# A change to a kernel

A Trainium2 kernel in raw Bass. Each change is traced through the code before it is run; then its result is given, and at the end why.

## The inputs

The reference program's inputs, by name, type and shape:

~~~text
L0_attn_x: float32 [16, 256, 256]
L0_attn_W_in: float32 [9248, 256]
L0_attn_conv_w: float32 [512, 1, 4]
L0_attn_conv_b: float32 [512]
L0_attn_A_log: float32 [32]
L0_attn_D_param: float32 [512]
L0_attn_dt_bias: float32 [32]
L0_attn_W_out: float32 [256, 512]
L0_ffn_gate_w: float32 [8, 256]
L0_ffn_w_up: float32 [704, 256]
L0_ffn_w_gate: float32 [704, 256]
L0_ffn_w_down: float32 [256, 704]
L0_ffn_up_A: float32 [8, 16, 256]
L0_ffn_up_B: float32 [8, 704, 16]
L0_ffn_gate_A: float32 [8, 16, 256]
L0_ffn_gate_B: float32 [8, 704, 16]
L0_ffn_down_A: float32 [8, 16, 704]
L0_ffn_down_B: float32 [8, 256, 16]
~~~

## The kernel

This version passes the check below. Parts that the changes do not touch are left out, as marked.

~~~python
import math
from contextlib import ExitStack
import concourse.bass as bass
from concourse import mybir
F32 = mybir.dt.float32
F32R = mybir.dt.float32r
ACT = mybir.ActivationFunctionType
ALU = mybir.AluOpType
AX_X = mybir.AxisListType.X
P = 128
SEQS, SEQ, DM = 16, 256, 256
TOK = SEQS * SEQ
TILES = TOK // P
KT = DM // P
H, HD, N = 32, 16, 128
DI = H * HD
CT = DI // P
TAPS = 4
GH = 4
GROUPS = H // GH
GCH = GH * HD
PH = 2
PCH = PH * HD
CPS = SEQ // P
BLK = 512
NBLK = TOK // BLK
TPB = BLK // P
E, R = 8, 16
HID = 704
HT = (HID + P - 1) // P
HP = HT * P
FULL = HID // P
LAST = HID - FULL * P
EPS = 1e-5
LORA_ALPHA = 2.0
NEG = -1.0e30
def f32(ap):
    return ap.bitcast(F32)
class Scope:
# ... lines 40 to 42 left out
    def sb(self, name, shape, dt=F32):
        return self.ctx.enter_context(self.nc.sbuf_tensor(f"{self.stage}_{name}", shape, dt))
    def bank(self, name):
        return self.ctx.enter_context(self.nc.psum_tensor(f"{self.stage}_{name}", [P, 512], F32))
    def sem(self, name):
        made = self.nc.alloc_semaphore(f"{self.stage}_{name}")
        self.over.append(made)
        return made
def three_passes(pe, out, wh, wl, xh, xl, start, stop, skip=False):
    pe.matmul(out, wh, xh, start=start, stop=False, skip_group_check=skip)
    pe.matmul(out, wh, xl, start=False, stop=False, skip_group_check=skip)
    return pe.matmul(out, wl, xh, start=False, stop=stop, skip_group_check=skip)
def at_least(eng, sem, value):
    if not isinstance(value, int) or value > 0:
        eng.wait_ge(sem, value)
def finish_moments(v, st, mean, rstd, stats_done, step, var_ready, root_done, rstd_done):
# ... lines 59 to 63 left out
    v.scalar_tensor_tensor(rstd[:], rstd[:], 0.25, rstd[:], ALU.mult, ALU.mult).then_inc(step, 1)
    v.tensor_tensor(st[:, :, 0], st[:, :, 2], st[:, :, 5], ALU.add).then_inc(step, 1)
    v.wait_ge(step, 5)
    v.scalar_tensor_tensor(rstd[:], st[:, :, 0], 1.0 / DM, rstd[:], ALU.mult, ALU.add).then_inc(step, 1)
    v.wait_ge(step, 6)
    v.tensor_scalar(rstd[:], rstd[:], EPS, None, ALU.add).then_inc(var_ready, 1)
    v.wait_ge(root_done, 1)
    v.reciprocal(rstd[:], rstd[:]).then_inc(rstd_done, 1)
    v.wait_ge(rstd_done, 1)
def stage_heads(nc, d, keep):
# ... lines 74 to 79 stand in the diff
        VSTEP = 2 * PCH + HD
        LW = SEQ + P
        ncumT = sc.sb("cumT", [P, TILES, H])
# ... lines 83 to 85 left out
        w_h = [sc.sb(f"w_h{j}", [P, KT, 2 * N], F32R) for j in range(GH)]
        w_l = [sc.sb(f"w_l{j}", [P, KT, 2 * N], F32R) for j in range(GH)]
        bc = [sc.sb(f"bc{k}", [P, 2, 2, BLK], F32R) for k in range(2)]
        with ExitStack() as later:
            sl = Scope(nc, later, "hd")
            cum = [sl.sb("cum0", [P, GH, BLK])]
# ... lines 92 to 101 left out
        with ExitStack() as later:
# ... lines 103 to 106 left out
            wgate = Weights(sl, "gate", [
# ... lines 108 to 111 left out
        with ExitStack() as later:
# ... lines 113 to 116 left out
            yst = [sl.sb(f"yst{k}", [PCH, BLK]) for k in range(4)]
# ... lines 118 to 126 left out
        st = sc.sb("st", [P, TILES, 6])
        PAD = TAPS - 1
        vbuf = [sc.sb(f"vbuf{k}", [P, PAD + SEQ]) for k in range(2)]
        shift = sc.sb("shift", [P, TILES])
        taps = sc.sb("taps", [P, CT, TAPS])
        conv_b = sc.sb("conv_b", [P, CT])
# ... lines 133 to 142 stand in the diff
        PB = 2
        x_in = [sc.sem(f"x_in{c}") for c in range(8)]
        stats_done, step, var_ready, root_done, rstd_done, norm_ready = (
            sc.sem(n) for n in ("stats_done", "step", "var_ready", "root_done", "rstd_done", "norm_ready"))
        small_in, pad_ready = sc.sem("small_in"), sc.sem("pad_ready")
        xn0_ready, xn1_ready, tr_done, xhi_done, xlo_done = (
            sc.sem(n) for n in ("xn0_ready", "xn1_ready", "tr_done", "xhi_done", "xlo_done"))
        v_done, acc_done, vbuf_done, dt_done, dt_evac, conv_step, pconv_step, silu_done = (
            sc.sem(n) for n in ("v_done", "acc_done", "vbuf_done", "dt_done", "dt_evac", "conv_step",
# ... lines 152 to 157 left out
        az_done, ex_done, ln_done, sp_done, ld_done, cum_done, cumtr_done, cumT_done = (
# ... lines 159 to 161 left out
        const_in, zeroed = sc.sem("const_in"), sc.sem("zeroed")
# ... lines 163 to 166 left out
        y_out = [sc.sem(f"y_out{k}") for k in range(4)]
# ... lines 168 to 170 left out
        p_done, bh_done, bl_done, c_done = (sc.sem(n) for n in ("p_done", "bh_done", "bl_done", "c_done"))
        mt_done, mh_done, ml_done, pv_done, ylo_done, yhi_done, y_evac = (
            sc.sem(n) for n in ("mt_done", "mh_done", "ml_done", "pv_done", "ylo_done", "yhi_done", "y_evac"))
# ... lines 174 to 178 left out
        PARTS = (slice(0, CUT), slice(CUT, TILES))
        SLOTS = SEQS + 1
        MIDSLOT = 10
# ... lines 182 to 187 stand in the diff
        def chunk(c):
            return slice(c * W, (c + 1) * W)
        def place(t):
            i = t // GH
            return i, i // NBLK, i % NBLK, t % GH
# ... lines 193 to 197 left out
        def _(sp):
# ... lines 199 to 223 left out
            def load(i):
# ... lines 225 to 234 left out
                for s in range(2):
                    sp.dma_start(vst[k][:, CPS * s:CPS * (s + 1), :],
                                 d["val"][2 * q + s, :, :, g * GCH:(g + 1) * GCH]).then_inc(v_in[k], 16)
            def load_vT(i):
                g, q, k = i // NBLK, i % NBLK, i % 2
                at_least(sp, yhi_done, 2 * (i - 1))
# ... lines 241 to 252 stand in the diff
                             (a_log, "a_log")):
                sp.dma_start(dst[:], d[src]).then_inc(small_in, 16)
# ... lines 255 to 295 left out
        def _(pool):
# ... lines 297 to 325 left out
            def diag(k, part):
                row = GH * VSTEP
# ... lines 328 to 372 left out
        def _(pe):
# ... lines 374 to 455 left out
            def value(t, s, c, low):
                i, g, q, j = place(t)
                bank = ps_y[t // PH % 2]
# ... lines 459 to 502 left out
            def values(t):
# ... lines 504 to 506 left out
                for s in range(2):
                    for c in range(CPS):
# ... lines 509 to 514 stand in the diff
                if t == 0:
                    pe.wait_ge(cumT_done, CPS)
# ... lines 517 to 519 left out
                if t in (4, 10, 15):
                    c = (4, 10, 15).index(t) + 1
# ... lines 522 to 531 stand in the diff
                act.wait_ge(var_ready, part + 1)
                act.activation(rstd[:, PARTS[part]], rstd[:, PARTS[part]], ACT.Sqrt).then_inc(root_done, 1)
            def normalise(s):
                t = s * CPS
                act.wait_ge(norm_ready, 1 if t < CUT else 2)
                at_least(act, tr_done, s - 1)
                act.activation(xn[s % 2][:, 0, :], x_sb[:, t, :], ACT.Identity, bias=shift[:, t:t + 1],
                               scale=rstd[:, t:t + 1]).then_inc(xn0_ready, 1)
# ... lines 540 to 549 left out
            def step_sizes(n):
                act.wait_ge(dt_done, n + 1)
                rows = slice(H * (n % 2), H * (n % 2 + 1))
# ... lines 553 to 628 left out
            for t in range(UNITS + 1):
                if t < UNITS:
# ... lines 631 to 637 left out
                    act.activation(bc[t % 2][:, 0, 1, :], ps_p[(2 * t + 1) % PB][:], ACT.Copy).then_inc(bh_done, 1)
# ... lines 639 to 641 left out
                        exponential(0)
                    if t in (2, 3):
# ... lines 644 to 649 stand in the diff
                        act.wait_ge(mt_done, 2 * (t - 1) + s + 1)
                        act.activation(m_h[(t - 1) % 2][:, s, :], ps_c[s][:, 0:LW], ACT.Copy).then_inc(mh_done, 1)
# ... lines 652 to 656 left out
                if t == 7:
                    for c in range(2, CH):
                        decay_ln(c)
                if t in (8, 12):
                    decay_scale(t // 4)
# ... lines 662 to 668 stand in the diff
                for t in range(first, end):
                    if t % 4 == 0:
                        v.wait_ge(x_in[t // 4], 16)
                    v.bn_stats(st[:, t, :], x_sb[:, t, :]).then_inc(stats_done, 1)
            def finish_moments(part):
# ... lines 674 to 676 left out
                v.tensor_tensor(m, t[:, :, 1], t[:, :, 4], ALU.add).then_inc(step, 1)
# ... lines 678 to 777 left out
            for t in range(UNITS + 1):
                if t < UNITS:
                    i, g, q, j = place(t)
                    for b in range(2):
                        v.wait_ge(bh_done, 2 * t + b + 1)
                        v.tensor_tensor(bc[t % 2][:, 1, b, :], ps_p[(2 * t + b) % PB][:], f32(bc[t % 2][:, 0, b, :]),
                                        ALU.subtract).then_inc(bl_done, 1)
                    if t in (2, 3):
# ... lines 786 to 791 stand in the diff
                        v.wait_ge(c_done, 2 * (t - 1) + s + 1)
                        v.tensor_tensor(ps_c[s][:, 0:LW], ps_c[s][:, 0:LW], dec[(t - 1) % 3][:, s, :], ALU.mult
# ... lines 794 to 797 left out
                    for s in range(2):
                        v.wait_ge(mh_done, 2 * (t - 1) + s + 1)
                        v.tensor_tensor(m_l[(t - 1) % 2][:, s, :], ps_c[s][:, 0:LW], f32(m_h[(t - 1) % 2][:, s, :]),
                                        ALU.subtract).then_inc(ml_done, 1)
                if t in (0, 7, 11):
                    decay_softplus((0, 7, 11).index(t) + 1)
                if t in (2, 9, 13):
                    decay_scan((2, 9, 13).index(t) + 1)
                if t in (4, 11, 15):
                    decay_rows((4, 11, 15).index(t) + 1, ps_o[0][:, 0:SEQ])
# ... lines 808 to 814 stand in the diff
        self.raws = [sc.sb(f"{name}_{label}", list(hi.shape)) for label, hi, _, _ in items]
        self.loaded = [sc.sem(f"{name}_{label}_loaded") for label, _, _, _ in items]
        self.zeroed, self.hi_done, self.lo_done = (
            sc.sem(f"{name}_{n}") for n in ("zeroed", "hi_done", "lo_done"))
    def zero(self, pool):
        for raw in self.raws:
            pool.memset(raw[:], 0.0).then_inc(self.zeroed, 1)
# ... lines 822 to 826 left out
    def split_hi(self, act, first=0, end=None):
        for i, (_, hi, _, loads) in list(enumerate(self.items))[first:end]:
            act.wait_ge(self.loaded[i], 16 * len(loads))
            act.activation(hi[:], self.raws[i][:], ACT.Copy).then_inc(self.hi_done, 1)
    def split_lo(self, eng):
        for i, (_, hi, lo, _) in enumerate(self.items):
            eng.wait_ge(self.hi_done, i + 1)
            eng.tensor_tensor(lo[:], self.raws[i][:], f32(hi[:]), ALU.subtract).then_inc(self.lo_done, 1)
class StagedWeights:
    def __init__(self, sc, name, items, raws):
        self.items, self.raws = items, raws
        self.names = [label for label, _, _, _ in items]
        self.loaded = [sc.sem(f"{name}_{label}_loaded") for label in self.names]
        self.hi_done, self.lo_done = (sc.sem(f"{name}_{n}") for n in ("hi_done", "lo_done"))
# ... lines 841 to 844 left out
    def split_hi(self, act, label):
        i = self.names.index(label)
        _, hi, _, loads = self.items[i]
        act.wait_ge(self.loaded[i], 16 * len(loads))
        act.activation(hi, self.raws[label], ACT.Copy).then_inc(self.hi_done, 1)
    def split_lo(self, eng, label):
        i = self.names.index(label)
        _, hi, lo, _ = self.items[i]
        eng.wait_ge(self.hi_done, i + 1)
        eng.tensor_tensor(lo, self.raws[label], f32(hi), ALU.subtract).then_inc(self.lo_done, 1)
class Routing:
# ... lines 856 to 868 left out
        self.lg = tile(P, TILES, E)
# ... lines 870 to 879 left out
        self.small_in, self.step, self.top_done, self.hot_done, self.topT_done, self.hotT_done = (
            sc.sem(n) for n in ("small_in", "step", "top_done", "hot_done", "topT_done", "hotT_done"))
# ... lines 882 to 886 left out
    def find(self, v, p, r):
        a, b = self.PARTS[p]
        on = slice(a * TPB, b * TPB)
        tiles = (b - a) * TPB
        wide = [P, tiles, E]
        best, lg, cand, step = self.best_of[:, on], self.lg[:, on, :], self.cand[:, 0:tiles, :], self.step
# ... lines 893 to 910 left out
    def turn(self, pe, p, top_at, hot_at):
        pe.wait_ge(self.top_done, 2 * (p + 1))
        for c in range(CPS):
            last = pe.transpose(top_at[:, c * P:(c + 1) * P], self.top[p][:, c, :, :].rearrange("p r s -> p (r s)"),
                                self.ident)
        last.then_inc(self.topT_done, 1)
        pe.wait_ge(self.hot_done, 2 * (p + 1))
        for i, g in enumerate(self.groups(p)):
            last = pe.transpose(hot_at[:, i * P:(i + 1) * P],
                                self.hot[:, g * 8:(g + 1) * 8, :, :].rearrange("p t r e -> p (t r e)"), self.ident)
        last.then_inc(self.hotT_done, 1)
    def highest(self, v, p, top_at):
        v.wait_ge(self.topT_done, p + 1)
        v.tensor_reduce(self.mx[p], top_at, AX_X, ALU.max).then_inc(self.mx_step, 1)
        v.wait_ge(self.mx_step, p + 1)
        v.tensor_scalar(self.mx[p], self.mx[p], -1.0, None, ALU.mult).then_inc(self.mx_done, 1)
    def soften(self, act, p, top_at, hot_at):
        act.wait_ge(self.mx_done, p + 1)
        act.activation(self.soft[p], top_at, ACT.Exp, bias=self.mx[p], accum_out=self.tot[p]).then_inc(self.soft_exp, 1)
        act.wait_ge(self.hotT_done, p + 1)
# ... lines 931 to 951 left out
def stage_back(nc, d, keep, expert_items, routing):
    with ExitStack() as ctx:
        sc = Scope(nc, ctx, "bk")
        xh, xl, wg_h, wg_l = (keep[n] for n in ("xh", "xl", "wg_h", "wg_l"))
        msk0, wbc0 = keep["msk0"], keep["wbc0"]
        ident, rank, lg = routing.ident, routing.rank, routing.lg
# ... lines 958 to 960 left out
        raw_a, raw_b = sc.sb("raw_a", [P, 2048]), sc.sb("raw_b", [P, 1536])
        def two(tile, at, a, b):
# ... lines 963 to 972 left out
        gaps = (raw_b[:, HID:HP], raw_b[:, HP + FULL * P:HP + HID])
# ... lines 974 to 976 left out
        yb = [sc.sb(f"yb{k}", [P, CT, BLK]) for k in range(2)]
        sg = [sc.sb(f"sg{ct}", [P, BLK]) for ct in range(CT)]
        u_h = [sc.sb(f"u_h{k}", [P, CT, BLK], F32R) for k in range(2)]
        u_l = [sc.sb(f"u_l{k}", [P, CT, BLK], F32R) for k in range(2)]
        x_sb = [sc.sb(f"x{k}", [P, TPB, DM]) for k in range(2)]
        xn = sc.sb("xn", [P, TPB, DM])
# ... lines 983 to 992 stand in the diff
        hot_at = ps_lt[:, SEQ:SEQ + P]
        y_in, x_in, x1_out, x2_out = ([sc.sem(f"{n}{k}") for k in range(2)] for n in ("y_in", "x_in", "x1_out", "x2_out"))
        g_done, sg_done, u_done, uh_done, ul_done, o_done, x_done, stats_done, moment_step = (
            sc.sem(n) for n in ("g_done", "sg_done", "u_done", "uh_done", "ul_done", "o_done", "x_done",
                                "stats_done", "moment_step"))
        var_ready, root_done, rstd_done, xn_ready, tr_done, hi_done, lo_done = (
            sc.sem(n) for n in ("var_ready", "root_done", "rstd_done", "xn_ready", "tr_done", "hi_done", "lo_done"))
        l_done, lT_done, lt_done, lg_done, zeroed, first_in = (
            sc.sem(n) for n in ("l_done", "lT_done", "lt_done", "lg_done", "zeroed", "first_in"))
        LASTSTEP = NBLK + 3
        block = ctx.enter_context(nc.Block())
        def live(n):
            return 0 <= n < NBLK
        def place(m):
# ... lines 1007 to 1029 stand in the diff
            sp.dma_start(ident, d["ident"]).then_inc(routing.small_in, 16)
# ... lines 1031 to 1037 stand in the diff
                    m = s - 2
                    sp.wait_ge(x_done, 2 * (m + 1))
                    sp.dma_start(d["x1"][:, m * TPB:(m + 1) * TPB, :], x_sb[m % 2][:]).then_inc(x1_out[m % 2], 16)
                    if live(s):
                        load_x(s)
                if s in LOADS:
                    labels, last, count = LOADS[s]
                    sp.wait_ge(last.lo_done, count)
# ... lines 1046 to 1055 left out
                if s == 8:
                    sp.wait_ge(routing.out, routing.stored(0))
                    for r in range(2):
                        sp.dma_start(msk0[:, r, :], d["hot"][r * E:(r + 1) * E, 0:BLK].unsqueeze(1)
                                     .broadcast_to([E, R, BLK])).then_inc(first_in, 16)
                    sp.dma_start(wbc0[:], d["soft"][:, 0:BLK].partition_broadcast(P)).then_inc(first_in, 16)
            sp.wait_ge(first_in, 48)
            for k in range(2):
                sp.wait_ge(x1_out[k], 16 * (NBLK // 2))
                sp.wait_ge(x2_out[k], 32 * ((NBLK - k) // 2))
        @block.tensor
        def _(pe):
# ... lines 1068 to 1074 stand in the diff
                                            kt == 0, kt == KT - 1)
                    last.then_inc(g_done, 1)
            def project_out(m):
# ... lines 1078 to 1083 stand in the diff
                    for q in (2 * b, 2 * b + 1):
                        tok = slice(q * P, (q + 1) * P)
                        for ct in range(CT):
                            last = three_passes(pe, ps_o[b][:, (q % 2) * DM:(q % 2 + 1) * DM],
# ... lines 1088 to 1090 left out
            def turn(m):
                if m == 0:
                    pe.wait_ge(routing.small_in, 32)
                pe.wait_ge(xn_ready, m + 1)
                at_least(pe, lo_done, m)
                for kt in range(KT):
                    for q in range(TPB):
                        last = pe.transpose(ps_t[kt][:, q * P:(q + 1) * P], xn[:, q, kt * P:(kt + 1) * P], ident)
                last.then_inc(tr_done, 1)
            def logits(m):
# ... lines 1101 to 1108 left out
                last.then_inc(l_done, 1)
            def turn_logits(m):
                pe.wait_ge(lT_done, m + 1)
                at_least(pe, lg_done, m)
                if m == 3:
                    pe.wait_ge(routing.soft_exp, 1)
                    pe.wait_ge(routing.hot_copied, 1)
                for q in range(TPB):
# ... lines 1117 to 1154 stand in the diff
                        act.wait_ge(u_done, CT * s + ct + 1)
                        act.activation(u_h[s % 2][:, ct, :], yb[s % 2][:, ct, :], ACT.Copy).then_inc(uh_done, 1)
                if s == 1:
# ... lines 1158 to 1163 stand in the diff
                if live(s - 2):
                    m = s - 2
                    act.wait_ge(tr_done, m + 1)
                    at_least(act, l_done, m - 1)
                    if m > 0:
                        at_least(act, x2_out[(m - 1) % 2], 32 * ((m - 1) // 2))
                    for kt in range(KT):
                        last = act.activation(x2h[place(m)][:, kt, :], ps_t[kt][:], ACT.Copy)
                    last.then_inc(hi_done, 1)
                if s >= NBLK:
                    for label in SPLITS.get(s, ()):
                        expert_w.split_hi(act, label)
        @block.gpsimd
        def _(pool):
            for part in (raw_b[:, 0:KT * P], *gaps):
                pool.memset(part, 0.0).then_inc(zeroed, 1)
# ... lines 1180 to 1187 stand in the diff
                    expert_w.split_lo(pool, label)
        @block.vector
        def _(v):
            def low(s, ct):
                v.wait_ge(uh_done, CT * s + ct + 1)
# ... lines 1193 to 1204 left out
            def residual(m):
                k = m % 2
                v.wait_ge(x_in[k], 16 * (m // 2 + 1))
                for b in range(2):
                    v.wait_ge(o_done, 2 * m + b + 1)
                    two = x_sb[k][:, 2 * b:2 * b + 2, :]
                    v.tensor_tensor(two, ps_o[b][:].rearrange("p (q d) -> p q d", q=2), two, ALU.add).then_inc(x_done, 1)
# ... lines 1212 to 1240 stand in the diff
                if live(s - 2):
                    normalise(s - 2)
# ... lines 1243 to 1249 left out
                if live(s - 1):
                    residual(s - 1)
# ... lines 1252 to 1260 stand in the diff
EXPERT_WEIGHTS = (("bu", [HP], 1, 0), ("bg", [HP], 1, 768), ("au", [KT, P], 0, 0), ("ag", [KT, P], 0, 256),
                  ("wu", [KT, HP], 0, 512), ("wg", [KT, FULL * P], 1, 1536), ("da", [HT, P], 1, 2816),
                  ("wd", [HT, DM], 0, 2048), ("db", [DM], 1, 3584))
def expert_weights(xh, xl, d):
    w = {}
    for name, shape, half, at in EXPERT_WEIGHTS:
        for part, place in (("h", xh), ("l", xl)):
# ... lines 1268 to 1288 left out
def stage_experts(nc, d, w, keep, routing):
    with ExitStack() as ctx:
        sc = Scope(nc, ctx, "ffn")
# ... lines 1292 to 1295 left out
        x2h = [keep["x2h0"], sc.sb("x2h1", [P, KT, BLK], F32R)]
        x2l = [keep["x2l0"], sc.sb("x2l1", [P, KT, BLK], F32R)]
# ... lines 1298 to 1308 left out
        mix_h, mix_l = (sc.sb(n, [P, HT, BLK], F32R) for n in ("mix_h", "mix_l"))
        z_f = [keep["late"][:, r * BLK:(r + 1) * BLK] for r in range(2)]
# ... lines 1311 to 1318 stand in the diff
            [sc.sem(f"{n}{k}") for k in range(2)] for n in ("x2_in", "msk_in", "w_in", "x1_in", "out_done"))
        ax_done, mdif_done, amf_done, amh_done, aml_done = (
            sc.sem(n) for n in ("ax_done", "mdif_done", "amf_done", "amh_done", "aml_done"))
        ug0_done, ug1_done, s0_done, s1_done, p0_done, p1_done = (
            sc.sem(n) for n in ("ug0_done", "ug1_done", "s0_done", "s1_done", "p0_done", "p1_done"))
        chf_done, chh_done, chl_done, mixf_done, mixh_done, mixl_done, da_done = (
            sc.sem(n) for n in ("chf_done", "chh_done", "chl_done", "mixf_done", "mixh_done", "mixl_done",
                                "da_done"))
        zp_done, zf_done, zh_done, zl_done, fin_done, fin_evac = (
# ... lines 1328 to 1334 left out
        def gate_of(h):
            h %= HT
            return ps_g[h % 2][LAST:2 * LAST, :] if h == FULL else ps_g[h % 2][:]
        def up_of(h):
            h %= HT
# ... lines 1340 to 1350 stand in the diff
                for h in range(HT):
                    step(n, h, k)
# ... lines 1353 to 1359 left out
        def live(n, end):
            return not isinstance(n, int) or 0 <= n < end
# ... lines 1362 to 1403 left out
        def _(pe):
            def a_x(n, k):
                at_least(pe, x2_in[k], 16 * (n + k))
                for b, (w_h, w_l) in enumerate(((au_h, au_l), (ag_h, ag_l))):
                    at_least(pe, fin_evac, 2 * (n - 2) + b + 1)
                    at_least(pe, amf_done, 4 * n)
                    for kt in range(KT):
# ... lines 1411 to 1427 stand in the diff
                if h == 5 and live(n + 1, NBLK):
                    a_x(n + 1, 1 - k)
                hid = slice(h * P, (h + 1) * P)
                if live(c, STEPS):
# ... lines 1432 to 1441 left out
                    for out, w_h, w_l, b_h, b_l, a, read in () if h == FULL else (
# ... lines 1443 to 1445 left out
                        for kt in range(KT):
                            three_passes(pe, out[:], w_h[:, kt, hid], w_l[:, kt, hid],
                                         x2h[k][:, kt, :], x2l[k][:, kt, :], kt == 0, False)
                        pe.wait_ge(aml_done, 4 * n + a + 1)
# ... lines 1450 to 1459 stand in the diff
                    prev = slice(hh * P, (hh + 1) * P)
                    pe.wait_ge(p0_done, c)
# ... lines 1462 to 1561 left out
        def _(v):
# ... lines 1563 to 1574 left out
            def step(n, h, k):
# ... lines 1576 to 1606 left out
                if h == 4 and live(n - 1, NBLK):
                    m, kk = n - 1, 1 - k
                    v.wait_ge(x1_in[kk], 8 * (m - kk) + 16)
                    for b in range(2):
                        v.wait_ge(fin_done, 2 * m + b + 1)
                        two = xo[kk][:, 2 * b:2 * b + 2, :]
# ... lines 1613 to 1635 left out
def program(nc, d):
    before = len(Scope.over)
    with ExitStack() as whole:
        sm = Scope(nc, whole, "m")
# ... lines 1640 to 1645 stand in the diff
            stage_heads(nc, d, keep)
        nc.clear_and_free_semaphores(Scope.over[before:])
        nc.all_engine_barrier()
        keep.update(x2h0=sm.sb("x2h0", [P, KT, BLK], F32R), x2l0=sm.sb("x2l0", [P, KT, BLK], F32R),
                    msk0=sm.sb("msk0", [P, 2, BLK]), wbc0=sm.sb("wbc0", [P, 2, BLK]), late=sm.sb("late", [P, 4 * BLK]))
# ... lines 1651 to 1654 left out
def kernel(**inputs):
# ... lines 1656 to 1688 left out
    }
    nc = bacc.Bacc("TRN2", target_bir_lowering=False, num_devices=1)
# ... lines 1691 to 1697 stand in the diff
    d["out"] = nc.dram_tensor("out", [SEQS, SEQ, DM], F32, kind="ExternalOutput").ap()
    program(nc, d)
    r = run_bass_kernel_spmd(nc, [arrays], core_ids=[0])
    return r.results[0]["out"]
~~~

## The check

Each version is built for the chip and then run in the instruction-level simulator with its race detector on. The run must end, and the outputs must be finite and agree with the reference within bounds. A version can fail by a data race, a semaphore race, a deadlock, NaN or inf, wrong values, a read of memory that it has not written, or a refusal by the build. The simulator fills memory that was never written with NaN and refuses most reads of bytes that still belong to an earlier tile.

## Change 1, to the kernel above

~~~diff
--- before.py
+++ after.py
@@ -74,6 +74,7 @@
     with ExitStack() as ctx:
         sc = Scope(nc, ctx, "hd")
         mean, rstd, xh, xl = (keep[n] for n in ("mean", "rstd", "xh", "xl"))
+        wg_h, wg_l = keep["wg_h"], keep["wg_l"]
         CH = 4
         RING = 6
         W = TOK // 2 // CH
@@ -133,10 +134,9 @@
         dt_bias = sc.sb("dt_bias", [2 * H, 1])
         a_log, na = sc.sb("a_log", [2 * H, 1]), sc.sb("na", [2 * H, 1])
         d_param = sc.sb("d_param", [PCH, GH // PH, GROUPS])
-        ps_t = sc.bank("ps_t")
-        ps_v = [[sc.bank(f"ps_v{k}{b}") for b in range(2)] for k in range(2)]
+        ps_o, ps_t = keep["banks"][0:2], keep["banks"][2]
+        ps_v = [[keep["banks"][3], sc.bank("ps_v01")], [sc.bank("ps_v10"), sc.bank("ps_v11")]]
         ps_dt = sc.bank("ps_dt")
-        ps_o = [sc.bank(f"ps_o{k}") for k in range(2)]
         ps_p = [ps_t, ps_v[0][0]]
         ps_c = [ps_v[0][1], ps_dt]
         ps_y = [ps_v[1][0], ps_v[1][1]]
@@ -182,6 +182,7 @@
         ITERS = GROUPS * NBLK
         UNITS = GH * ITERS
         HALVES = UNITS // PH
+        SPLIT_GATE = (UNITS - 15, UNITS - 13)
         block = ctx.enter_context(nc.Block())
         def live(n):
             return 0 <= n < SEQS
@@ -241,12 +242,12 @@
                 sp.dma_start(vT[k][:], d["vT"][g * GCH:(g + 1) * GCH, q * BLK:(q + 1) * BLK]
                              .rearrange("(a c) l -> c a l", c=PCH)).then_inc(vT_in[k], 16)
             def store(i):
-                first = i // NBLK * SEQS + 2 * (i % NBLK)
+                g, q = i // NBLK, i % NBLK
                 for a in range(GH // PH):
                     h = 2 * i + a
                     sp.wait_ge(y_evac, h + 1)
-                    sp.dma_start(d["y"][first:first + 2, a * PCH:(a + 1) * PCH, :].rearrange("s c l -> c s l"),
-                                 yst[h % 4][:].rearrange("c (s l) -> c s l", s=2)).then_inc(y_out[h % 4], 16)
+                    row = g % 2 * GCH + a * PCH
+                    sp.dma_start(d["y"][q, row:row + PCH, g // 2, :], yst[h % 4][:]).then_inc(y_out[h % 4], 16)
             for c in range(2):
                 load_x(c)
             for dst, src in ((ident, "ident"), (taps, "taps"), (conv_b, "conv_b"), (dt_bias, "dt_bias"),
@@ -509,6 +510,16 @@
                         value(t, s, c, False)
                         last = value(t, s, c, True)
                 last.then_inc(pv_done, 1)
+            def first_gate(ct):
+                if ct == 0:
+                    pe.wait_ge(wgate.lo_done, KT)
+                    pe.wait_ge(cumT_done, CPS * CH)
+                if ct == 2:
+                    pe.wait_ge(bl_done, 2 * UNITS)
+                bank = keep["banks"][ct]
+                for kt in range(KT):
+                    three_passes(pe, bank[:], wg_h[:, kt, ct * P:(ct + 1) * P], wg_l[:, kt, ct * P:(ct + 1) * P],
+                                 xh[:, kt, 0:BLK], xl[:, kt, 0:BLK], kt == 0, kt == KT - 1)
             for t in range(UNITS + 3):
                 if t < UNITS:
                     project(t)
@@ -522,10 +533,17 @@
                     pe.wait_ge(vtok_c0, SEQS)
                     pe.wait_ge(cumT_done, CPS * c)
                     transpose_cum(c, ps_o[0])
+                if t == UNITS:
+                    first_gate(0)
                 if 1 <= t <= UNITS:
                     scores_and_values(t - 1, t - 3 if t >= 3 else None)
+                if t == UNITS:
+                    first_gate(1)
                 if t > UNITS:
                     values(t - 3)
+                if t == UNITS + 1:
+                    first_gate(2)
+            first_gate(3)
         @block.scalar
         def _(act):
             def root(part):
@@ -644,6 +662,10 @@
                         copy_rows(SEQS - 4 + t)
                     if g + 1 < GROUPS and to_split(q, j) is not None:
                         split_weights(g + 1, to_split(q, j))
+                    if t in SPLIT_GATE:
+                        kt = SPLIT_GATE.index(t)
+                        act.wait_ge(wgate.loaded[0], 16)
+                        act.activation(wg_h[:, kt, :], wgate.raws[0][:, kt, :], ACT.Copy).then_inc(wgate.hi_done, 1)
                 if t >= 1:
                     at_least(act, pv_done, t - 2)
                     for s in range(2):
@@ -662,7 +684,6 @@
                 if t % PH == 0 and t >= 4:
                     copy_low(t // PH - 2)
             copy_low(HALVES - 1)
-            wgate.split_hi(act)
         @block.vector
         def _(v):
             def moments(first, end):
@@ -786,6 +807,11 @@
                         copy_rows(SEQS - 4 + t)
                     if g + 1 < GROUPS and to_split(q, j) is not None:
                         split_weights(g + 1, to_split(q, j))
+                    if t in SPLIT_GATE:
+                        kt = SPLIT_GATE.index(t)
+                        v.wait_ge(wgate.hi_done, kt + 1)
+                        v.tensor_tensor(wg_l[:, kt, :], wgate.raws[0][:, kt, :], f32(wg_h[:, kt, :]), ALU.subtract
+                                        ).then_inc(wgate.lo_done, 1)
                 if t >= 1:
                     v.wait_ge(exp_done, t)
                     for s in range(2):
@@ -808,7 +834,6 @@
                 if t in (3, 5):
                     decay_abs((t + 1) // 2)
             evacuate(HALVES - 1)
-            wgate.split_lo(v)
 class Weights:
     def __init__(self, sc, name, items):
         self.items = items
@@ -983,10 +1008,11 @@
         x2h = [keep["x2h0"]] + [sc.sb(f"x2h{k}", [P, KT, BLK], F32R) for k in range(2)]
         x2l = [keep["x2l0"]] + [sc.sb(f"x2l{k}", [P, KT, BLK], F32R) for k in range(2)]
         lgT = sc.sb("lgT", [P, BLK])
+        idle = sc.sb("idle", [P, 1])
         st = [sc.sb(f"st{k}", [P, TPB, 6]) for k in range(2)]
         mean, rstd = ([sc.sb(f"{n}{k}", [P, TPB]) for k in range(2)] for n in ("mean", "rstd"))
-        ps_g = [sc.bank(f"ps_g{k}") for k in range(2)]
-        ps_o = [sc.bank(f"ps_o{b}") for b in range(2)]
+        first_gate = keep["banks"]
+        ps_g, ps_o = first_gate[0:2], first_gate[2:4]
         ps_t = [sc.bank(f"ps_t{kt}") for kt in range(KT)]
         ps_l, ps_lt = sc.bank("ps_l"), sc.bank("ps_lt")
         top_at = ps_lt[0:4 * routing.PARTS[0][1], 0:SEQ]
@@ -1007,23 +1033,19 @@
             return 0 if m == 0 else 1 + (m - 1) % 2
         @block.sync
         def _(sp):
-            y_view = d["y"].rearrange("(c f s) r l -> f r c s l", c=CT, f=2)
             x_view = d["x"].rearrange("s (c p) d -> p (s c) d", p=P)
-            def load_y(n):
-                k = n % 2
+            def load_y(n, half):
                 at_least(sp, ul_done, CT * (n - 1))
-                for half in range(2):
-                    rows = slice(half * GCH, (half + 1) * GCH)
-                    for ct in range(CT):
-                        sp.dma_start(yb[k][rows, ct, :].rearrange("p (s l) -> p s l", l=SEQ),
-                                     y_view[half, :, ct, n * 2:n * 2 + 2, :]).then_inc(y_in[k], 16)
+                two = slice(2 * half, 2 * half + 2)
+                sp.dma_start(yb[n % 2][:, two, :], d["y"][n, :, two, :]).then_inc(y_in[n % 2], 16)
             def load_x(n):
                 k = n % 2
                 at_least(sp, xn_ready, n - 1)
                 at_least(sp, x1_out[k], 16 * (n // 2))
                 sp.dma_start(x_sb[k][:], x_view[:, n * TPB:(n + 1) * TPB, :]).then_inc(x_in[k], 16)
-            load_y(0)
+            load_y(0, 0)
             out_w.load(sp, "out")
+            load_y(0, 1)
             load_x(0)
             sp.wait_ge(zeroed, 3)
             route_w.load(sp, "route")
@@ -1031,7 +1053,8 @@
             sp.dma_start(rank, d["rank"]).then_inc(routing.small_in, 16)
             for s in range(LASTSTEP):
                 if live(s + 1):
-                    load_y(s + 1)
+                    for half in range(2):
+                        load_y(s + 1, half)
                 if s == 0:
                     load_x(1)
                 if live(s - 2):
@@ -1068,7 +1091,7 @@
             def gate(n):
                 cols = slice(n * BLK, (n + 1) * BLK)
                 for ct in range(CT):
-                    at_least(pe, sg_done, CT * n + ct - 1)
+                    pe.wait_ge(sg_done, ct + 1 if n == 1 and ct < 2 else CT * n + ct - 1)
                     for kt in range(KT):
                         last = three_passes(pe, ps_g[ct % 2][:], wg_h[:, kt, ct * P:(ct + 1) * P],
                                             wg_l[:, kt, ct * P:(ct + 1) * P], xh[:, kt, cols], xl[:, kt, cols],
@@ -1078,6 +1101,7 @@
                 k = m % 2
                 if m == 0:
                     pe.wait_ge(out_w.lo_done, 1)
+                    pe.wait_ge(sg_done, CT)
                 pe.wait_ge(ul_done, CT * (m + 1))
                 for b in range(2):
                     at_least(pe, x_done, 2 * (m - 1) + b + 1)
@@ -1117,38 +1141,36 @@
                     last = pe.transpose(ps_lt[:, q * P:(q + 1) * P], lgT[:, q * P:(q + 1) * P], ident)
                 last.then_inc(lt_done, 1)
             for s in range(LASTSTEP):
-                if live(s):
+                if 0 < s < NBLK:
                     gate(s)
                 if s == 6:
                     pe.wait_ge(lg_done, 3)
                     routing.turn(pe, 0, top_at, hot_at)
-                if s < NBLK and live(s - 3):
+                if s >= NBLK and live(s - 3):
                     logits(s - 3)
                 if live(s - 1):
                     project_out(s - 1)
-                if s >= NBLK:
+                if s < NBLK and live(s - 3):
                     logits(s - 3)
+                if s < NBLK and live(s - 2):
+                    turn(s - 2)
                 if live(s - 3):
                     turn_logits(s - 3)
-                if live(s - 2):
+                if s >= NBLK and live(s - 2):
                     turn(s - 2)
         @block.scalar
         def _(act):
             for s in range(LASTSTEP):
                 if live(s):
                     for ct in range(CT):
-                        act.wait_ge(g_done, CT * s + ct + 1)
+                        at_least(act, g_done, CT * (s - 1) + ct + 1)
                         at_least(act, u_done, CT * (s - 1) + ct + 1)
-                        act.activation(sg[ct][:], ps_g[ct % 2][:], ACT.Silu).then_inc(sg_done, 1)
+                        act.activation(sg[ct][:], (ps_g[ct % 2] if s else first_gate[ct])[:], ACT.Silu).then_inc(sg_done, 1)
                 if s == 0:
                     out_w.split_hi(act, "out")
                 if live(s - 2):
                     act.wait_ge(var_ready, s - 1)
                     act.activation(rstd[s % 2][:], rstd[s % 2][:], ACT.Sqrt).then_inc(root_done, 1)
-                if live(s - 3):
-                    act.wait_ge(l_done, s - 2)
-                    at_least(act, lt_done, s - 3)
-                    act.activation(lgT[:], ps_l[:], ACT.Copy).then_inc(lT_done, 1)
                 if live(s):
                     at_least(act, o_done, 2 * (s - 1))
                     for ct in range(CT):
@@ -1158,6 +1180,12 @@
                     route_w.split_hi(act, "route")
                 if s == 6:
                     routing.soften(act, 0, top_at, hot_at)
+                if live(s - 3):
+                    act.wait_ge(l_done, s - 2)
+                    at_least(act, lt_done, s - 3)
+                    act.activation(lgT[:], ps_l[:], ACT.Copy).then_inc(lT_done, 1)
+                if live(s - 2) and live(s + 1):
+                    act.activation(idle[:], idle[:], ACT.Silu)
                 if s < NBLK:
                     for label in SPLITS.get(s, ()):
                         expert_w.split_hi(act, label)
@@ -1180,8 +1208,8 @@
             for s in range(LASTSTEP):
                 if live(s):
                     k = s % 2
-                    pool.wait_ge(y_in[k], 128 * (s // 2 + 1))
                     for ct in range(CT):
+                        pool.wait_ge(y_in[k], 32 * (s // 2) + 16 * (ct // 2 + 1))
                         pool.wait_ge(sg_done, CT * s + ct + 1)
                         pool.tensor_tensor(yb[k][:, ct, :], yb[k][:, ct, :], sg[ct][:], ALU.mult).then_inc(u_done, 1)
                 for label in SPLITS.get(s, ()):
@@ -1212,29 +1240,35 @@
                     for q in range(2 * b, 2 * b + 2):
                         v.wait_ge(x_done, 2 * m + b + 1)
                         v.bn_stats(st[k][:, q, :], x_sb[k][:, q, :]).then_inc(stats_done, 1)
+            def moments(m):
+                k = m % 2
+                sums, dif, var = st[k][:, :, 0], st[k][:, :, 3], rstd[k][:]
                 v.wait_ge(stats_done, TPB * (m + 1))
-                v.tensor_tensor(mean[k][:], st[k][:, :, 1], st[k][:, :, 4], ALU.add).then_inc(moment_step, 1)
-                v.tensor_tensor(rstd[k][:], st[k][:, :, 1], st[k][:, :, 4], ALU.subtract).then_inc(moment_step, 1)
-                v.wait_ge(moment_step, 6 * m + 2)
-                v.tensor_scalar(mean[k][:], mean[k][:], 0.5, None, ALU.mult).then_inc(moment_step, 1)
-                v.scalar_tensor_tensor(rstd[k][:], rstd[k][:], 0.25, rstd[k][:], ALU.mult, ALU.mult
+                v.tensor_tensor(sums, st[k][:, :, 1], st[k][:, :, 4], ALU.add).then_inc(moment_step, 1)
+                v.tensor_tensor(dif, st[k][:, :, 1], st[k][:, :, 4], ALU.subtract).then_inc(moment_step, 1)
+                v.scalar_tensor_tensor(var, st[k][:, :, 2], EPS * DM, st[k][:, :, 5], ALU.add, ALU.add
                                        ).then_inc(moment_step, 1)
-                v.tensor_tensor(st[k][:, :, 0], st[k][:, :, 2], st[k][:, :, 5], ALU.add).then_inc(moment_step, 1)
-                v.wait_ge(moment_step, 6 * m + 5)
-                v.scalar_tensor_tensor(rstd[k][:], st[k][:, :, 0], 1.0 / DM, rstd[k][:], ALU.mult, ALU.add
-                                       ).then_inc(moment_step, 1)
-                v.wait_ge(moment_step, 6 * m + 6)
-                v.tensor_scalar(rstd[k][:], rstd[k][:], EPS, None, ALU.add).then_inc(var_ready, 1)
+                v.wait_ge(moment_step, 5 * m + 2)
+                v.scalar_tensor_tensor(dif, dif, 0.25, dif, ALU.mult, ALU.mult).then_inc(moment_step, 1)
+                v.tensor_scalar(mean[k][:], sums, 0.5, None, ALU.mult).then_inc(moment_step, 1)
+                v.wait_ge(moment_step, 5 * m + 5)
+                v.scalar_tensor_tensor(var, var, 1.0 / DM, dif, ALU.mult, ALU.add).then_inc(var_ready, 1)
+            def split_low(m):
+                v.wait_ge(hi_done, m + 1)
+                for kt in range(KT):
+                    last = v.tensor_tensor(x2l[place(m)][:, kt, :], ps_t[kt][:], f32(x2h[place(m)][:, kt, :]), ALU.subtract)
+                last.then_inc(lo_done, 1)
+            def copy_logits(m):
+                v.wait_ge(lt_done, m + 1)
+                v.tensor_copy(lg[:, m * TPB:(m + 1) * TPB, :],
+                              ps_lt[:].rearrange("p (q e) -> p q e", q=TPB)[:, :, 0:E]).then_inc(lg_done, 1)
             for s in range(LASTSTEP):
                 if s == 0:
                     out_w.split_lo(v, "out")
                 if live(s - 3):
-                    m = s - 3
-                    v.wait_ge(hi_done, m + 1)
-                    for kt in range(KT):
-                        last = v.tensor_tensor(x2l[place(m)][:, kt, :], ps_t[kt][:], f32(x2h[place(m)][:, kt, :]),
-                                               ALU.subtract)
-                    last.then_inc(lo_done, 1)
+                    split_low(s - 3)
+                if live(s - 2):
+                    moments(s - 2)
                 if live(s):
                     low(s, 0)
                     low(s, 1)
@@ -1252,9 +1286,7 @@
                 if s == 6:
                     routing.share(v, 0)
                 if live(s - 3):
-                    v.wait_ge(lt_done, s - 2)
-                    v.tensor_copy(lg[:, (s - 3) * TPB:(s - 2) * TPB, :],
-                                  ps_lt[:].rearrange("p (q e) -> p q e", q=TPB)[:, :, 0:E]).then_inc(lg_done, 1)
+                    copy_logits(s - 3)
                 if s in (4, 5):
                     v.wait_ge(lg_done, 2)
                     routing.find(v, 0, s - 4)
@@ -1311,8 +1343,7 @@
         z_h, z_l = sc.sb("z_h", [P, BLK], F32R), sc.sb("z_l", [P, BLK], F32R)
         ps_u = [sc.bank(f"ps_u{j}") for j in range(2)]
         ps_g = [sc.bank(f"ps_g{j}") for j in range(2)]
-        ps_d = [sc.bank(f"ps_d{r}") for r in range(2)]
-        ps_a = [sc.bank(f"ps_a{b}") for b in range(2)]
+        ps_d, ps_a = keep["banks"][0:2], keep["banks"][2:4]
         top_at = ps_d[0][0:4 * (NBLK - routing.PARTS[1][0]), 0:SEQ]
         hot_at = ps_d[1][:, 0:len(routing.groups(1)) * P]
         x2_in, msk_in, w_in, x1_in, out_done = (
@@ -1340,11 +1371,12 @@
             return ps_g[h % 2][0:LAST, :] if h == FULL else ps_u[h % 2][:]
         def low_of(hi, lo, h):
             return (hi, slice(LAST, 2 * LAST)) if h % HT == FULL else (lo, slice(0, P))
-        def down_passes(pe, out, hi, lo, w_h, w_l, h, start, stop, swap):
+        def down_passes(pe, out, hi, lo, w_h, w_l, h, start, stop, swap, skip=False):
             terms = [(hi, w_h), (hi, w_l)] if h == FULL else [(hi, w_h), (lo, w_h), (hi, w_l)]
             for m, (x, w) in enumerate(terms):
                 a, b = (x, w) if swap else (w, x)
-                last = pe.matmul(out, a, b, start=start and m == 0, stop=stop and m == len(terms) - 1)
+                last = pe.matmul(out, a, b, start=start and m == 0, stop=stop and m == len(terms) - 1,
+                                 skip_group_check=skip)
             return last
         def walk(eng, step):
             def blocks(n, k):
@@ -1411,17 +1443,23 @@
                         last = three_passes(pe, ps_a[b][:], w_h[:, kt, :], w_l[:, kt, :],
                                             x2h[k][:, kt, :], x2l[k][:, kt, :], kt == 0, kt == KT - 1)
                     last.then_inc(ax_done, 1)
-            def output(n, k):
-                pe.wait_ge(mixl_done, HT * (n + 1))
+            def output(n, hidden):
+                for h in hidden:
+                    if h == 0:
+                        pe.wait_ge(amf_done, 4 * NBLK if isinstance(n, int) and n == NBLK - 1 else 4 * (n + 2))
+                        at_least(pe, fin_evac, 2 * n)
+                    pe.wait_ge(mixl_done, HT * n + h + 1)
+                    for q in range(TPB):
+                        tok = slice(q * P, (q + 1) * P)
+                        down_passes(pe, ps_a[q // 2][:, (q % 2) * DM:(q % 2 + 1) * DM], mix_h[:, h, tok], mix_l[:, h, tok],
+                                    wd_h[:, h, :], wd_l[:, h, :], h, h == 0 and q % 2 == 0, False, True, True)
+            def output_last(n):
                 pe.wait_ge(zl_done, n + 1)
                 for b in range(2):
                     for q in (2 * b, 2 * b + 1):
                         tok = slice(q * P, (q + 1) * P)
-                        out = ps_a[b][:, (q % 2) * DM:(q % 2 + 1) * DM]
-                        for h in range(HT):
-                            down_passes(pe, out, mix_h[:, h, tok], mix_l[:, h, tok],
-                                        wd_h[:, h, :], wd_l[:, h, :], h, h == 0, False, True)
-                        last = three_passes(pe, out, z_h[:, tok], z_l[:, tok], db_h[:], db_l[:], False, True)
+                        last = three_passes(pe, ps_a[b][:, (q % 2) * DM:(q % 2 + 1) * DM], z_h[:, tok], z_l[:, tok],
+                                            db_h[:], db_l[:], False, q % 2 == 1, True)
                     last.then_inc(fin_done, 1)
             def step(n, h, k):
                 c = n * HT + h
@@ -1450,10 +1488,10 @@
                         last = three_passes(pe, out[:], b_h[:, hid], b_l[:, hid],
                                             am_h[k][:, a, :], am_l[k][:, a, :], False, True)
                     last.then_inc(ug0_done, 1)
-                if h == 4 and live(n - 1, NBLK):
-                    if live(n, NBLK):
-                        pe.wait_ge(amf_done, 4 * (n + 1))
-                    output(n - 1, 1 - k)
+                if live(n - 1, NBLK):
+                    output(n - 1, {1: (0, 1), 2: (2, 3), 3: (4,), 4: (5,)}.get(h, ()))
+                    if h == 4:
+                        output_last(n - 1)
                 if live(c - 1, STEPS):
                     hh = (h - 1) % HT
                     nn, kk = (n, k) if h >= 1 else (n - 1, 1 - k)
@@ -1640,6 +1678,7 @@
         keep = {"xh": sm.sb("xh", [P, KT, TOK], F32R), "xl": sm.sb("xl", [P, KT, TOK], F32R)}
         for n in ("wg_h", "wg_l"):
             keep[n] = sm.sb(n, [P, KT, DI], F32R)
+        keep["banks"] = [sm.bank(f"bank{b}") for b in range(4)]
         with ExitStack() as ctx:
             sc = Scope(nc, ctx, "k")
             keep.update(mean=sc.sb("mean", [P, TILES]), rstd=sc.sb("rstd", [P, TILES]))
@@ -1691,7 +1730,7 @@
     d = {n: nc.dram_tensor(n, v.shape, mybir.dt.from_np(v.dtype), kind="ExternalInput").ap()
          for n, v in arrays.items()}
     for n, shape, dt in (("vT", [DI, TOK], F32), ("val", [SEQS, P, CPS, DI], F32),
-                         ("cum", [H, TOK], F32), ("y", [GROUPS * SEQS, GCH, SEQ], F32), ("x1", [P, TILES, DM], F32),
+                         ("cum", [H, TOK], F32), ("y", [NBLK, P, CT, BLK], F32), ("x1", [P, TILES, DM], F32),
                          ("x2h", [NBLK, P, KT, BLK], F32), ("x2l", [NBLK, P, KT, BLK], F32),
                          ("hot", [2 * E, TOK], F32), ("soft", [2, TOK], F32)):
         d[n] = nc.dram_tensor(f"{n}_scratch", shape, dt, kind="Internal").ap()
~~~

### Trace

1. The diff, hunk by hunk.
- heads: `wg_h, wg_l` come from `keep`. Banks ps_o[0], ps_o[1], ps_t and ps_v[0][0] become `keep["banks"][0..3]`. `SPLIT_GATE` is UNITS-15 and UNITS-13.
- `store`: the y scratch becomes [NBLK, P, CT, BLK].
- PE: `first_gate(0..3)` is added at the tail. Act and vector split the gate weights inside the loop instead of after it.
- back: new `idle` [P,1]; ps_g and ps_o are the kept banks; `load_y(n, half)` issues two DMAs per block on `y_in[n % 2]`; the `gate` and `project_out` waits change; PE order changes.
- back, act: Silu of block 0 reads `first_gate[ct]`, the lgT copy moves later, and an `idle` Silu is added. Pool: one y_in wait per ct. Vector: `moments` has five steps, and helpers are factored out.
- experts: ps_d and ps_a are kept banks; `output` is spread over h = 1..4 and `output_last` follows.

2. y layout. GCH = 64, PCH = 32. Channel g*64 + a*32 + c should be ct*128 + partition. `row = g % 2 * GCH + a * PCH` with plane g//2 gives (g//2)*128 + (g%2)*64 + a*32 + c = g*64 + a*32 + c. For g=7, a=1: row 96 to 127, ct 3. The source `yst` is [32, 512] and the target slice is [32, 512]. Shapes and indices agree.

3. Gate split. UNITS = 4*8*8 = 256, so t = 241 and t = 243. Act waits `loaded[0], 16`, writes wg_h plane kt and raises hi_done to kt+1. Vector waits for that count and raises lo_done to 1, then 2. PE waits `wgate.lo_done, KT` = 2 at t = 256. All act before PE needs them, so no cycle appears here. Whether the raw load is issued early enough stands in left-out lines.

4. Do the `first_gate` banks collide with readers? Banks 0 and 1 are ps_o, used by `transpose_cum` and the moments work. `cumT_done, CPS * CH` = 8 is waited first, covering the last cum evacuation. Banks 2 and 3 are ps_p; `first_gate(2)` waits `bl_done, 2 * UNITS` = 512, the last reader of both, and bh_done is waited by each of those subtractions. Block 0 of the gate starts each bank with kt == 0. The barrier between stages separates the silu read from the writes, as `nc.all_engine_barrier()` follows.

5. Bank count: kept 4; heads adds ps_v01, ps_v10, ps_v11, ps_dt = 8. Back adds ps_t0, ps_t1, ps_l, ps_lt = 8. Experts adds ps_u and ps_g = 8. Eight banks exist; the space holds.

6. Back, gate counts. Act for s=0 waits g_done through `at_least(..., CT*(-1)+ct+1)`, at most 0, so nothing. For s=1 it waits 1..4, which `gate(1)` raises. `gate(1)`: ct 0 waits sg_done 1 (bank 0 read), ct 1 waits 2, ct 2 waits 5, ct 3 waits 6. sg_done 5 is the Silu of s=1, ct=0, needing g_done 1 and u_done 1. Reachable. `gate(2)` ct 0 waits 7, the last reader of bank 0 in block 1. `project_out(0)` waits sg_done 4 before writing banks 2 and 3, whose last readers are Silu ct 2 and 3. That closes.

7. Now y_in. Old: eight DMAs per block and `pool.wait_ge(y_in[k], 128 * (s // 2 + 1))`, a full total. New: `sp.dma_start(yb[n % 2][:, two, :], ...).then_inc(y_in[n % 2], 16)` twice, and `pool.wait_ge(y_in[k], 32 * (s // 2) + 16 * (ct // 2 + 1))`. At s=0, ct=0 the wait is 16, meant for half 0. `load_y(0, 0)`, `out_w.load`, `load_y(0, 1)` are issued on sp; does anything hold half 1 back until half 0 has landed? `at_least(sp, ul_done, CT * (n - 1))` is -4 at n=0, hence no wait. For n=1 the two calls are adjacent in `for half in range(2)`, with ul_done 0 for both. Later blocks, n=4: both wait ul_done 12, so both are again in flight together.

8. May the 16 come from half 1? The Trainium skill, in its DMA page on why a DMA increments by 16, says up to 16 engines each post their own +1 and that with two DMAs in flight on one semaphore the wait can pass before the first has landed, seen as stale partitions. Its queue page adds that completion is not FIFO per issuing engine. So 16 may be, for example, 12 of half 0 and 4 of half 1. `pool.tensor_tensor(yb[k][:, ct, :], ...)` for ct 0 then reads planes whose bytes are unordered with the DMA write. The sums at ct >= 2 (32, then 64 and so on) are full totals; the ct < 2 waits are not. The printed waits elsewhere that cover several DMAs use totals: `first_in, 48`, `16 * len(loads)`, `small_in, 32`. This one has no closing line.

9. `idle`. Its only uses are the allocation and `act.activation(idle[:], idle[:], ACT.Silu)`, first at s=2. The memsets cover raw_b and the gaps only. Nothing writes it under that name first, so the read takes either NaN fill or leftover bytes of the heads stage. A real second fault, first met two steps later than step 7's wait. Its result feeds no output.

10. `moments`. Five increments per m on moment_step: sums, dif and var make 5m+3; the wait 5m+2 guards dif and sums. Could 5m+2 be met before dif ends? One in-order engine posts the three in order, so 5m+2 means sums and dif. The wait 5m+5 covers var and dif squared. EPS*DM/DM restores EPS. Values agree.

11. Experts. Output h=0 for q even starts the bank and clears its bits; q odd has start False and overwrites clear columns, the idiom for two groups in one bank. The amf wait is 4*(n+2) for a middle block, that is 4 per block through the next one, before ps_a is rewritten. `a_x(n+1)` comes at h=5 after `output_last` at h=4 and waits fin_evac. The counts agree; the mix rewrite waits are left out.

12. Weighing. The y_in wait is met at s=0 of the back stage, holds on every schedule as an ambiguous wait, and precedes the unwritten `idle` read at s=2. The forecast is a semaphore race, with the uninitialised read as the runner-up.

Verdict before the run: it fails with a semaphore race (chance of passing: 8 in 100).

### Result

The version failed with a semaphore race.

~~~text
SemaphoreRace: Pool (I-24388) waits for semaphore $130 bk_y_in0 >= 16, which can be met by SP (I-23181) (incremented it to 16) and also by SP (I-23183) (incremented it to 32): on hardware the wait may pass after either.
~~~

## Trying a fix

Steps 7 and 8 found it: I-23181 and I-23183 are SP's two half loads on $130 `bk_y_in0`, and Pool's I-24388 is the wait for 16. Each half of each slot needs its own semaphore. Step 9's unwritten `idle` is mended too.

~~~diff
--- before.py
+++ after.py
@@ -1018,5 +1018,6 @@
         top_at = ps_lt[0:4 * routing.PARTS[0][1], 0:SEQ]
         hot_at = ps_lt[:, SEQ:SEQ + P]
-        y_in, x_in, x1_out, x2_out = ([sc.sem(f"{n}{k}") for k in range(2)] for n in ("y_in", "x_in", "x1_out", "x2_out"))
+        y_in = [[sc.sem(f"y_in{k}{half}") for half in range(2)] for k in range(2)]
+        x_in, x1_out, x2_out = ([sc.sem(f"{n}{k}") for k in range(2)] for n in ("x_in", "x1_out", "x2_out"))
         g_done, sg_done, u_done, uh_done, ul_done, o_done, x_done, stats_done, moment_step = (
             sc.sem(n) for n in ("g_done", "sg_done", "u_done", "uh_done", "ul_done", "o_done", "x_done",
@@ -1038,5 +1039,5 @@
                 at_least(sp, ul_done, CT * (n - 1))
                 two = slice(2 * half, 2 * half + 2)
-                sp.dma_start(yb[n % 2][:, two, :], d["y"][n, :, two, :]).then_inc(y_in[n % 2], 16)
+                sp.dma_start(yb[n % 2][:, two, :], d["y"][n, :, two, :]).then_inc(y_in[n % 2][half], 16)
             def load_x(n):
                 k = n % 2
@@ -1186,4 +1187,5 @@
                     act.activation(lgT[:], ps_l[:], ACT.Copy).then_inc(lT_done, 1)
                 if live(s - 2) and live(s + 1):
+                    act.wait_ge(zeroed, 4)
                     act.activation(idle[:], idle[:], ACT.Silu)
                 if s < NBLK:
@@ -1204,5 +1206,5 @@
         @block.gpsimd
         def _(pool):
-            for part in (raw_b[:, 0:KT * P], *gaps):
+            for part in (raw_b[:, 0:KT * P], *gaps, idle[:]):
                 pool.memset(part, 0.0).then_inc(zeroed, 1)
             for s in range(LASTSTEP):
@@ -1210,5 +1212,5 @@
                     k = s % 2
                     for ct in range(CT):
-                        pool.wait_ge(y_in[k], 32 * (s // 2) + 16 * (ct // 2 + 1))
+                        pool.wait_ge(y_in[k][ct // 2], 16 * (s // 2 + 1))
                         pool.wait_ge(sg_done, CT * s + ct + 1)
                         pool.tensor_tensor(yb[k][:, ct, :], yb[k][:, ct, :], sg[ct][:], ALU.mult).then_inc(u_done, 1)
~~~

Each `y_in[k][half]` now has one DMA in flight: the load two blocks later waits for `ul_done`, which follows Pool's wait. The count 16 * (s // 2 + 1) is then unambiguous. `idle` is the fourth memset, so SP's wait for 3 keeps its meaning. Two more semaphores are needed. The main remaining risk is a fault in the experts stage or in left-out lines that the first stop hid; a pass is more likely than not. Chance of passing: 76 in 100.

The patched version failed with a data race.

~~~text
PsumBankConflict: PSUM bank conflict (core 0): DVE READ(bk_ps_lt) and the earlier PE WRITE(bk_ps_lt) both use PSUM bank 7, partitions 0-31, and nothing orders them: the earlier instruction is PE instruction #9353 and engine DVE is only synchronized with PE instructions through #9352. Two engines may not access one 2048-byte PSUM bank within the same 32-partition quadrant at the same time, reads included and whether or not their bytes overlap (here partitions 0-127 on PE and 0-7 on DVE): the bank is one single-ported RAM per partition and the hardware does not arbitrate. On trn2 the NEFF runs to completion and NRT reports TRAINIUM_NC_ERROR_TYPE_PSUM_COLLISION (NRT_EXEC_COMPLETED_WITH_ERR, code 1004), a colliding read can return corrupted data and a colliding Activation or DVE write is mostly dropped; measured for every pairing of a PE write, an Activation read or write and a DVE read or write in one block, clean across quadrants and across banks. Order the two with a semaphore wait, or put them on different banks. (neuron-cc's scheduler fences such pairs, in a pass concourse does not 
~~~

### A second try, on top of the first

The first fault is gone; one it hid shows. The message, cut at its end, has DVE reading `ps_lt` on partitions 0-7, unordered with PE #9353. Likely `routing.highest` reads `top_at`: it waits for `topT_done`, on #9352, while `turn` goes on into `hot_at`, the same bank. Before the change, Act at s=6 waited for `l_done` 4, which PE raises after those transposes, ahead of its `uh_done` copies, and `low` took that order to DVE. Moving the `lgT` copy below `soften` removed it. DVE needs a wait for `hotT_done` 1. Placed before `normalise` it precedes the left-out lines that likely call `highest`, and `mx_done` carries it to Act's exponential. Inside `highest` it would also alter the experts stage, whose calls are not printed.

~~~diff
--- before.py
+++ after.py
@@ -1275,4 +1275,6 @@
                     low(s, 0)
                     low(s, 1)
+                if s == 6:
+                    v.wait_ge(routing.hotT_done, 1)
                 if live(s - 2):
                     normalise(s - 2)
~~~

At s=6 PE reaches `hotT_done` after `gate(6)` and waits for `lg_done` 3, `top_done` 2 and `hot_done` 2, likely all raised by s=5, so no cycle should appear. DVE then reads `top_at` only after the last write to `hot_at`. The risks are a call of `highest` placed elsewhere than assumed, and a further fault in later steps or the experts stage. A pass remains more likely than not. Chance of passing: 77 in 100.

The patched version passed the check.

The pass confirms the two patches together; no run tested the `idle` memset alone, and no chip ran it. They cure the printed faults: each half load has its own count, and DVE follows the `hotT_done` transposes. That wait also holds back `normalise(4)`, giving up its overlap with them. `highest`, just before its reduction, was another place. The call's position and the wait counts of `find` were guessed from left-out lines.

## Why change 1 failed

A wait that stands for one transfer must have a value that no other transfer in flight can help to reach. The Trainium skill's DMA page says the increment is up to 16 separate engine completions, and that sharing a semaphore between in-flight DMAs let a wait pass with partitions still stale on trn2. Before the change, `128 * (s // 2 + 1)` waited for all eight DMAs of the block, so no partial value was used. On a chip, Pool could multiply old bytes in `yb`; that outcome was not run here.

The second fault has its own rule, from the Trainium skill's PSUM page: two engines may not access one bank in the same quadrant at once, whatever the bytes, so the read has to be ordered against every write by the other engine to that bank and quadrant, and not only against those that made the data read. No direct wait likely gave that cover here before the change. It came through Act's `l_done` wait standing ahead of its `uh_done` copies, and the move of the `lgT` copy took it away.

The trace in hindsight. The forecast was right for the first stop. Steps 7 and 8 decided it.

The trace lists the later `lgT` copy in step 1 but follows no order that the old place carried. The bank conflict that the second run showed was missed.

Step 4 says of banks 0 and 1 "used by `transpose_cum` and the moments work". The printed moments lines touch `st`, `mean` and `rstd` and no bank; the printed users of `ps_o[0]` are `transpose_cum` and `decay_rows`. The use of `ps_o[1]` rests on left-out lines. The start of the raw gate load in step 3 also does.

Step 9's second fault is real in the printed code, though no message reached it. The patched version removes it with a memset of `idle[:]` and `act.wait_ge(zeroed, 4)`.

To carry over. When a change replaces a wait for the total of several DMAs by partial waits on the same semaphore, check at each partial value whether a second DMA on it can be in flight before the counted ones have landed; if so, the value does not say which transfer landed. When a change moves a wait, also check which other engines got their order through it.
